# A change to a kernel

A Trainium2 kernel in raw Bass. Each change is traced through the code before it is run; then its result is given, and at the end why.

## The inputs

From the reference program:

~~~python
kernel_name = 'mk_macaron_d2_jaxref_r8_a08d59'
~~~

The reference program's inputs, by name, type and shape:

~~~text
L0_attn_x: float32 [8, 256, 256]
L0_attn_W_in: float32 [1024, 256]
L0_attn_conv_w: float32 [512, 4]
L0_attn_conv_b: float32 [512]
L0_attn_Wx: float32 [160, 512]
L0_attn_dt_ln_w: float32 [128]
L0_attn_b_ln_w: float32 [16]
L0_attn_c_ln_w: float32 [16]
L0_attn_Wdt: float32 [512, 128]
L0_attn_dt_bias: float32 [512]
L0_attn_A: float32 [512, 16]
L0_attn_D: float32 [512]
L0_attn_Wout: float32 [256, 512]
L0_ffn_gate_w: float32 [16, 256]
L0_ffn_w13: float32 [16, 352, 256]
L0_ffn_w2: float32 [16, 256, 176]
L0_ffn_sw13: float32 [704, 256]
L0_ffn_sw2: float32 [256, 352]
L1_attn_Wq: float32 [256, 256]
L1_attn_bq: float32 [256]
L1_attn_Wk: float32 [256, 256]
L1_attn_bk: float32 [256]
L1_attn_Wv: float32 [256, 256]
L1_attn_bv: float32 [256]
L1_attn_Wo: float32 [256, 256]
L1_attn_bo: float32 [256]
L1_ffn_SU_ug: float32 [256]
L1_ffn_SU_dp: float32 [1024]
L1_ffn_Wscale_ug: float32 [2048]
L1_ffn_Wscale_dp: float32 [256]
L1_ffn_W_up: float32 [1024, 256]
L1_ffn_W_gate: float32 [1024, 256]
L1_ffn_W_down: float32 [256, 1024]
~~~

## The kernel

This version passes the check below. Parts that the changes do not touch are left out, as marked.

~~~python
from contextlib import ExitStack
import numpy as np
import concourse.bass as bass
from concourse import mybir
F32 = mybir.dt.float32
F32R = mybir.dt.float32r
ALU = mybir.AluOpType
ACT = mybir.ActivationFunctionType
AX_X = mybir.AxisListType.X
P = 128
BATCH, SEQ, HID = 8, 256, 256
TOK = BATCH * SEQ
TILES = TOK // P
CHUNK = 512
# ... lines 15 to 29 left out
class Sem:
    def __init__(self, k, name, per=0, credit=0, passes=0, total=0):
        self.per, self.key = per, k.kind + name
        key = self.key
        if key in k.used:
            self.sem, self.base = k.used[key]
        else:
            self.sem, self.base = k.ctx.enter_context(k.nc.semaphore(key)), credit
            if credit:
                k.credits.append(self)
        k.used[key] = self.sem, self.base + (total or passes * per)
    def at(self, count, it=0):
        v = it * self.per + (count + self.base)
        assert not isinstance(v, int) or v > 0, (self.key, count, it)
        return v
class Kern:
    def __init__(self, nc, ctx):
        self.nc, self.ctx, self.kind, self.credits, self.used = nc, ctx, "", [], {}
        self.base = 20480
        self.psum = ctx.enter_context(nc.psum_tensor("psum", [P, 8, 512], F32))
        self.X = self.keep("X", [P, TILES, HID])
# ... lines 51 to 61 left out
        self.nm = self.keep("mean_rstd", [P, 2, 2])
        self.half = self.keep("minus_half", [P, 16])
        self.gw = self.keep("gate_w_raw", [P, KB, NEXP])
        self.gwp = self.keep("gate_w_parts", [P, KB, 2 * NEXP], F32R)
        self.lgT = self.keep("logitsT_parts", [2 * NEXP, CHUNK])
        self.fold = self.keep("add_parts", [2 * NEXP, NEXP])
        self.lg = self.keep("logits", [P, TILES, NEXP])
        self.ex = self.keep("exps", [P, TILES, NEXP])
        self.mx = self.keep("top8", [P, TILES, 8])
        self.rest = self.keep("not_chosen", [P, TILES, NEXP])
        self.red = self.keep("row_stats", [P, TILES])
# ... lines 73 to 79 left out
    def at(self, name, shape, dt, off):
        return self.nc.alloc_sbuf_tensor_at(name, list(shape), dt, offset=off)
    def keep(self, name, shape, dt=F32):
        t = self.at(name, shape, dt, self.base)
        self.base += -(-4 * int(np.prod(shape[1:])) // 32) * 32
        return t
# ... lines 86 to 96 left out
    at = tile * P
# ... lines 98 to 114 left out
class Tail:
# ... lines 116 to 171 left out
    def bank(self, p=1):
# ... lines 173 to 189 left out
    def pe(self, e, c, slot):
        k, p = self.k, slot // 2
        if slot in (0, 2) and self.back:
            if slot == 0:
                e.wait_ge(self.src_ready.sem, self.src_ready.at(1, c))
            elif not self.two:
# ... lines 196 to 219 left out
    def act(self, e, c, slot):
        k, p = self.k, slot // 2
        if slot in (0, 2) and c < self.by_act:
            e.wait_ge(self.s_rs.sem, self.s_rs.at(p + 1, c))
            for j in range(2):
                m = e.activation(k.xst[:, p, j, :], k.X[:, c * 4 + 2 * p + j, :], ACT.Identity,
                                 bias=k.nm[:, p, j:j + 1], scale=k.rs[:, p, j:j + 1])
            m.then_inc(self.s_xs.sem, 1)
        if slot in (1, 3) and not self.last:
            e.wait_ge(self.s_fw.sem, self.s_fw.at(p + 1, c))
            e.activation(k.xH[:, :, bass.ds(c * CHUNK + p * 256, 256)],
                         self.bank(p).rearrange("p (k t) -> p k t", k=KB), ACT.Copy).then_inc(self.s_xH.sem, 1)
# ... lines 232 to 242 left out
        for kb in range(KB):
# ... lines 244 to 261 left out
    def keep_logits(self, e, c, bank):
        e.wait_ge(self.r_lgT.sem, self.r_lgT.at(1, c))
        e.activation(self.k.lgT[:], bank[0:2 * NEXP, :], ACT.Copy).then_inc(self.r_lgTs.sem, 1)
# ... lines 265 to 268 left out
    def gates_hi(self, e, c, bank):
        e.wait_ge(self.r_cT.sem, self.r_cT.at(1, c))
        e.activation(self.k.gate[:, bass.ds(c * CHUNK, CHUNK)], bank[0:NEXP, :], ACT.Copy).then_inc(self.r_cH.sem, 1)
    def choose(self, e, c, bank, part=None):
        k, t = self.k, 4 * self.n
        n = [(0, 2, 3 + 2 * t)[part or 0]]
# ... lines 275 to 277 left out
        def step(ins, wait=True):
# ... lines 279 to 282 left out
        if part in (None, 0):
            over = red.unsqueeze(2).broadcast_to([P, t, NEXP])
            e.wait_ge(self.r_lg.sem, self.r_lg.at(1, c))
            logits = bank[:, 0:t * NEXP].rearrange("p (j x) -> p j x", j=t)
            step(e.tensor_reduce(red, logits, AX_X, ALU.max))
            step(e.tensor_tensor(lg, logits, over, ALU.subtract), wait=(part is None))
        if part == 0:
            return
        if part in (None, 1):
# ... lines 292 to 298 left out
            for j in range(t):
                if j == 0:
                    k.own(e)
                step(e.match_replace(rest[:, j, :], mx[:, j, :], ex[:, j, :], 0.0), wait=(part is None and j == t - 1))
        if part == 1:
# ... lines 304 to 306 left out
        step(e.tensor_reduce(all6, lg, AX_X, ALU.add))
        step(e.tensor_scalar(all6, all6, 1e-20, None, ALU.add))
        step(e.reciprocal(inv, all6))
        step(e.tensor_tensor(lg, lg, inv.unsqueeze(2).broadcast_to([P, t, NEXP]), ALU.mult))
        assert n[0] == self.r_v.per, n[0]
    def store_gates(self, e, table, chunks=range(NCH)):
        for c in chunks:
            cols = slice(c * CHUNK, (c + 1) * CHUNK)
            e.wait_ge(self.r_cH.sem, self.r_cH.at(1, c))
            e.dma_start(table[:, cols], self.k.gate[:, cols]).then_inc(self.r_gd[c].sem, 16)
        for c in chunks:
            e.wait_ge(self.r_gd[c].sem, self.r_gd[c].at(16))
    def sync(self, e):
# ... lines 320 to 323 left out
        for p in range(2):
            e.wait_ge(self.s_add.sem, self.s_add.at(p + 1, NCH - 1))
            rows = slice((TILES - 4 + 2 * p) * P, (TILES - 2 + 2 * p) * P)
# ... lines 327 to 329 left out
    def pool(self, e, c, slot):
        if slot in (0, 2) and not self.last:
# ... lines 332 to 336 left out
            if c < self.by_act:
                e.tensor_tensor(k.rs[:, p, :], k.rs[:, p, :], k.half[:, 0:2], ALU.pow).then_inc(self.s_pw.sem, 1)
                e.wait_ge(self.s_pw.sem, self.s_pw.at(2 * p + 1, c))
                e.tensor_tensor(k.nm[:, p, :], k.mv[:, p, :, 0], k.rs[:, p, :], ALU.mult).then_inc(self.s_pw.sem, 1)
                e.wait_ge(self.s_pw.sem, self.s_pw.at(2 * p + 2, c))
                e.tensor_scalar(k.nm[:, p, :], k.nm[:, p, :], -1.0, None, ALU.mult).then_inc(self.s_rs.sem, 1)
# ... lines 343 to 375 left out
    def low(self, e, c, p):
# ... lines 377 to 380 left out
        cols = bass.ds(c * CHUNK + p * 256, 256)
        e.tensor_tensor(k.xL[:, :, cols], self.bank(p).rearrange("p (k t) -> p k t", k=KB),
                        k.xH[:, :, cols].bitcast(F32), ALU.subtract).then_inc(self.s_xL.sem, 1)
    def both(self, e, c, p):
        k, cols = self.k, bass.ds(c * CHUNK + p * 256, 256)
        e.wait_ge(self.s_fw.sem, self.s_fw.at(p + 1, c))
        e.tensor_copy(k.xH[:, :, cols], self.bank(p).rearrange("p (k t) -> p k t", k=KB)).then_inc(self.s_xH.sem, 1)
# ... lines 388 to 398 left out
class Glu:
    WCOLS = 2 * KB * P + HID
    PIECES = 5
# ... lines 402 to 412 left out
    def __init__(self, k, tag, sizes, pack, gates, before, tail, handed=False):
# ... lines 414 to 419 left out
        self.before, self.tail = before, tail
        k.kind = "glu_"
        self.steps = [(g, c, t) for g, n in enumerate(sizes) for c in range(NCH) for t in range(n)]
        self.index = {at: j for j, at in enumerate(self.steps)}
        self.N = N = len(self.steps)
# ... lines 425 to 471 left out
    def used(self, n):
        for g, size in enumerate(self.sizes):
# ... lines 474 to 501 left out
    def piece(self, e, j):
# ... lines 503 to 506 left out
        at, cols = i % self.PIECES, slice(c * CHUNK, (c + 1) * CHUNK)
# ... lines 508 to 513 left out
        for lo, hi, x in cuts:
            row = ones if x is None else table[x, cols]
            e.dma_start(self.gp[lo:hi, at, :], row.partition_broadcast(hi - lo)).then_inc(self.s_gp[at].sem, 16)
    def sync(self, e, meanwhile=None):
        if self.guest:
            self.clear(e)
        elif self.prev:
# ... lines 521 to 543 left out
    def gu(self, e, j):
# ... lines 545 to 552 left out
        cols = slice(c * CHUNK, (c + 1) * CHUNK)
        for half in range(2):
            for kb in range(KB):
                w = slice((half * KB + kb) * P, (half * KB + kb + 1) * P)
                m = three(e, k.psum[:, b + half, :], self.wH[slot][:, w], self.wL[slot][:, w],
                          k.xH[:, kb, cols], k.xL[:, kb, cols], kb == 0, kb == KB - 1)
            m.then_inc((self.s_gu if half else self.s_gs).sem, 1)
    def down(self, e, j):
# ... lines 561 to 564 left out
        w, slot, end = slice(2 * KB * P, 2 * KB * P + HID), self.tile(j) % self.G, t == self.sizes[g] - 1
        for n in range(4):
            rows = slice(n * P, (n + 1) * P)
# ... lines 568 to 613 left out
    def split_hi(self, e, n):
# ... lines 615 to 620 left out
        e.activation(self.wH[t][:], self.raw[:, r, :], ACT.Copy).then_inc(self.s_wH.sem, 1)
# ... lines 622 to 632 left out
    def scalar(self, e):
# ... lines 634 to 636 left out
        for j in range(self.N):
# ... lines 638 to 648 left out
            e.activation(self.hH[:, b, :], self.hb[:, b, :], ACT.Copy).then_inc(self.s_hH.sem, 1)
# ... lines 650 to 656 left out
            elif self.hands and j == self.N - 2:
# ... lines 658 to 660 left out
        elif not (self.hands or self.lends):
            self.tail.final(self.tail.act, e, self.next and self.next.lead_act)
    def take(self, e, n):
# ... lines 664 to 669 left out
        for p in range(2):
            if by_half and p == 0:
                e.wait_ge(self.s_half.sem, self.s_half.at(1))
            elif by_half:
# ... lines 674 to 680 left out
    def vector(self, e):
# ... lines 682 to 685 left out
        for j in range(self.N):
# ... lines 687 to 728 left out
            elif self.hands and j == self.N - 2:
# ... lines 730 to 733 left out
        elif not (self.hands or self.lends):
            self.tail.final(self.tail.dve, e, self.next and self.next.lead_dve)
class Entry:
# ... lines 737 to 753 left out
    def pe(self, e, j):
        t, ps = self.tail, self.k.psum
# ... lines 756 to 760 left out
        if j in self.LOGITS:
# ... lines 762 to 765 left out
            elif c:
# ... lines 767 to 779 left out
        t, ps = self.tail, self.k.psum
# ... lines 781 to 815 left out
    def dve_late(self, e, j):
# ... lines 817 to 822 left out
        for part in range(3):
            if j - part in self.TURN:
                c = self.TURN[j - part]
                t.choose(e, c, self.bank(c), part)
# ... lines 827 to 833 left out
class Reentry(Entry):
# ... lines 835 to 837 left out
    def pe(self, e, j):
# ... lines 839 to 841 left out
        elif j + 2 < self.PAIRS:
# ... lines 843 to 851 left out
class Scan:
    UNITS = 2 * NST
    N = NCH * UNITS
# ... lines 855 to 868 left out
    def __init__(self, k, tag, ins, before, tail, table):
        self.k, self.ins, self.before, self.tail, self.table = k, ins, before, tail, table
        k.kind = tag
        self.s_load, self.s_wh, self.s_wl = Sem(k, "load"), Sem(k, "wh"), Sem(k, "wl")
        self.s_one, self.s_zero, self.s_diag = Sem(k, "one"), Sem(k, "zero"), Sem(k, "diag")
# ... lines 874 to 877 left out
        self.s_ms, self.s_ln, self.s_rt, self.s_nm = Sem(k, "ms"), Sem(k, "ln"), Sem(k, "rt"), Sem(k, "nm")
# ... lines 879 to 890 left out
        for q in range(self.N):
            it = self.job(q)
# ... lines 893 to 898 left out
        self.sq = [new(f"squares{i}", [n, CHUNK]) for i, n in enumerate(self.NORM)]
        self.wt = [new(f"weighted{i}", [n, CHUNK]) for i, n in enumerate(self.NORM)]
# ... lines 901 to 910 left out
        at = a.off
# ... lines 912 to 916 left out
        self.hp = new("conv_in", [P, 2, 2, SEQ + KCONV - 1])
# ... lines 918 to 939 left out
    def job(self, q):
        c, r = divmod(q, self.UNITS)
        name, ahead, *half = self.JOBS.get(r, (None, 0))
        if c == NCH - 1 and r in self.LAST:
            name, ahead, *half = self.LAST[r]
        if c == 0 and r in self.START:
            name, ahead, *half = self.START[r]
        part = half[0] if half else None
        return (name, c + ahead, part) if name and 0 <= c + ahead < NCH else None
# ... lines 949 to 984 left out
    def early(self, e):
        e.wait_ge(self.s_load.sem, 16 * self.LOADS)
        w, step = self.raw.shape[1] // 4, self.PACE
        for n in range(4):
            if n % 2 == 0:
                e.wait_ge(self.prev.s_hL.sem, self.prev.s_hL.at(step + 1))
                step += 1
            e.tensor_copy(self.wH[:, n * w:(n + 1) * w], self.raw[:, n * w:(n + 1) * w]).then_inc(self.s_wh.sem, 1)
        e.wait_ge(self.s_wh.sem, self.s_wh.at(4))
        for n in range(4):
            if n % 2 == 0:
                e.wait_ge(self.prev.s_hL.sem, self.prev.s_hL.at(step + 1))
                step += 1
            e.tensor_tensor(self.wL[:, n * w:(n + 1) * w], self.raw[:, n * w:(n + 1) * w],
                            self.wH[:, n * w:(n + 1) * w].bitcast(F32), ALU.subtract).then_inc(self.s_wl.sem, 1)
        e.memset(self.mean[0][:], 1.0 / RANK).then_inc(self.s_one.sem, 1)
        e.memset(self.eps[:], EPS).then_inc(self.s_one.sem, 1)
        e.memset(self.hp[:, :, :, 0:KCONV - 1], 0.0).then_inc(self.s_one.sem, 1)
        for m in range(IB):
            e.wait_ge(self.prev.s_hL.sem, self.prev.s_hL.at(step + 1))
            step += 1
            for tap in range(KCONV):
                e.tensor_scalar(self.taps[:, m, tap, :], self.k.ident[:], self.cw[:, m, tap:tap + 1], None,
                                ALU.mult).then_inc(self.s_diag.sem, 1)
        for m in range(IB):
            e.tensor_scalar(self.Dd[:, m, :], self.k.ident[:], self.D[:, m:m + 1], None,
                            ALU.mult).then_inc(self.s_diag.sem, 1)
    def pool(self, e):
        def inputs(q):
# ... lines 1014 to 1021 left out
            e.tensor_tensor(self.st[q % self.NBUF][:], self.dtu[:, 2 * h:2 * h + 2, :],
                            self.Bs[:, q % self.RING, :].unsqueeze(1).broadcast_to([P, 2, CHUNK]),
# ... lines 1024 to 1059 left out
    def lost(self, e, c, h):
        b, m = 2 * c + h, slice(2 * h, 2 * h + 2)
# ... lines 1062 to 1064 left out
    def step(self, e, c, h):
        b, m = 2 * c + h, slice(2 * h, 2 * h + 2)
# ... lines 1067 to 1069 left out
    def times_u(self, e, c, h):
        b, m = 2 * c + h, slice(2 * h, 2 * h + 2)
# ... lines 1072 to 1080 left out
    def first_steps(self, e):
        m = slice(0, 2)
# ... lines 1083 to 1092 left out
    def vacant(self, e, prior):
# ... lines 1094 to 1099 left out
        elif name[0] == "h":
            e.wait_ge(self.s_hp.sem, self.s_hp.at(4 * c + i + 1))
        elif name[0] == "v":
            e.wait_ge(self.s_u.sem, self.s_u.at(4 * c + i + 1))
        elif name[0] == "g":
            e.wait_ge(self.s_sg.sem, self.s_sg.at(4 * c + i + 1))
        elif name[0:2] == "xp":
            e.wait_ge(self.s_xw.sem, self.s_xw.at(2 * c + i + 1))
        elif name[0:2] == "ms":
            e.wait_ge(self.s_ln.sem, self.s_ln.at(2 * c + i + 1))
        elif name[0:2] == "dt":
            e.wait_ge(self.s_relu.sem, self.s_relu.at(4 * c + i + 1))
        elif name[0:3] == "out":
            e.wait_ge(self.tail.s_add.sem, self.tail.s_add.at(i + 1, c))
        elif name[0:2] == "ln":
            e.wait_ge(self.tail.s_xL.sem, self.tail.s_xL.at(i + 1, c))
    def tensor(self, e):
        k, ps = self.k, self.k.psum
        def project(c, m, bank):
            cols = slice(c * CHUNK, (c + 1) * CHUNK)
            self.before.ready(e, c)
            for kb in range(KB):
                w = slice(kb * 2 * IN + m * P, kb * 2 * IN + (m + 1) * P)
                x = three(e, ps[:, bank, :], self.wH[:, w], self.wL[:, w], k.xH[:, kb, cols], k.xL[:, kb, cols],
                          kb == 0, kb == KB - 1)
            return x
        def conv(c, m, bank, part):
            e.wait_ge(self.s_hp.sem, self.s_hp.at(4 * c + m + 1))
            for tap in range(2 * part, 2 * part + 2):
                x = e.matmul(ps[:, bank, :].rearrange("p (s t) -> p s t", s=2), self.taps[:, m, tap, :],
                             self.hp[:, m % 2, :, tap:tap + SEQ], start=(tap == 0), stop=(tap == KCONV - 1))
            if part:
                x.then_inc(self.s_cv.sem, 1)
        def x_proj(c, i, bank, part):
            a, n = ((0, RANK), (RANK, 2 * NST))[i]
            for ib in range(2 * part, 2 * part + 2):
# ... lines 1136 to 1138 left out
            if part:
# ... lines 1140 to 1148 left out
        def output(c, p, bank, part):
            e.wait_ge(self.s_yg.sem, self.s_yg.at(2 * c + 2))
            for j in range(2) if part is None else (part,):
                rows = slice((2 * p + j) * P, (2 * p + j + 1) * P)
# ... lines 1153 to 1156 left out
        def job(it, bank):
            name, c, part = it
            if part != 1:
                self.vacant(e, self.prior[name, c])
            i = int(name[-1])
            if name[0] == "h":
                project(c, i, bank).then_inc(self.s_hin.sem, 1)
            elif name[0] == "g":
                project(c, IB + i, bank).then_inc(self.s_gin.sem, 1)
            elif name[0] == "v":
                conv(c, i, bank, part)
            elif name[0:2] == "xp":
                x_proj(c, i, bank, part)
            elif name[0:2] == "ms":
                mean(c, i, bank)
            elif name[0:2] == "dt":
                times(c, i, bank)
            elif name[0:3] == "out":
                output(c, i, bank, part)
            else:
                self.tail.home = ps[:, bank, :]
                self.tail.pe(e, c, 2 * i + 1)
                self.tail.home = None
        def begin():
# ... lines 1181 to 1186 left out
            for ib in range(IB):
                e.wait_ge(self.s_u.sem, self.s_u.at(ib + 1))
                for i, (a, n) in enumerate(((0, RANK), (RANK, 2 * NST))):
# ... lines 1190 to 1202 left out
            e.matmul(ps[:, self.BANK, :], self.pick[:, 0:1].broadcast_to([P, P]), self.bc[:, 0, :], start=True,
                     stop=True).then_inc(self.s_b0.sem, 1)
            e.wait_ge(self.s_relu.sem, self.s_relu.at(2))
        def spread(q):
# ... lines 1207 to 1210 left out
            e.matmul(ps[:, 6, :], self.pick[:, x:x + 1].broadcast_to([P, P]), self.bc[:, c % 2, :], start=True,
# ... lines 1212 to 1214 left out
        for q in range(self.N):
# ... lines 1216 to 1227 left out
            if self.job(q):
                job(self.job(q), self.BANK)
# ... lines 1230 to 1234 left out
        for i, bank in enumerate(self.ENDS):
            job((f"out{i}", NCH - 1, None), bank)
        if not self.next:
            self.tail.final(self.tail.pe, e)
    def scalar(self, e):
        k, ps = self.k, self.k.psum
# ... lines 1241 to 1243 left out
        def first_tap(i):
            e.wait_ge(self.s_hp.sem, self.s_hp.at(i + 1))
            e.activation(self.u(0, i).rearrange("p (s t) -> p s t", s=2), self.hp[:, i % 2, :, 0:SEQ], ACT.Copy,
                         scale=self.cw[:, i, 0:1]).then_inc(self.s_tap0.sem, 1)
        def weighted(c, i, bank):
            e.activation(self.wt[i][:], ps[0:self.NORM[i], bank, :], ACT.Copy,
                         scale=self.lnw[i][:]).then_inc(self.s_xw.sem, 1)
        def take(it, bank):
# ... lines 1252 to 1256 left out
            if name[0] == "h":
# ... lines 1258 to 1260 left out
                e.activation(self.hp[:, i % 2, :, KCONV - 1:], ps[:, bank, :].rearrange("p (s t) -> p s t", s=2),
                             ACT.Copy).then_inc(self.s_hp.sem, 1)
            elif name[0] == "v":
# ... lines 1264 to 1272 left out
            elif name[0] == "g":
# ... lines 1274 to 1278 left out
            elif name[0:2] == "xp":
# ... lines 1280 to 1289 left out
            elif name[0:2] == "ms":
# ... lines 1291 to 1295 left out
            elif name[0:2] == "dt":
# ... lines 1297 to 1304 left out
            elif name[0:2] == "ln":
# ... lines 1306 to 1308 left out
        def log(c, h):
# ... lines 1310 to 1313 left out
            e.activation(self.t[:], self.ax[:], ACT.Copy, bias=1.0).then_inc(self.s_w.sem, 1)
# ... lines 1315 to 1318 left out
            if b:
                e.wait_ge(self.s_l.sem, self.s_l.at(b + 1))
                e.activation(self.t[:], self.t[:], ACT.Copy, bias=-1.0).then_inc(self.s_w1.sem, 1)
# ... lines 1322 to 1335 left out
        def rows_hi(c):
# ... lines 1337 to 1339 left out
            e.activation(self.bc[0:2 * NST, c % 2, :], self.wt[1][:], ACT.Copy).then_inc(self.s_bH.sem, 1)
        e.wait_ge(self.s_one.sem, self.s_one.at(3))
        self.prev.freed(e)
        for it, bank in ((("h0", 0), 0), (("h1", 0), 1), (("v0", 0), None), (("h2", 0), 2), (("v1", 0), None),
                         (("h3", 0), 3), (("v2", 0), None), (("v3", 0), None)):
# ... lines 1345 to 1358 left out
        for q in range(self.N):
# ... lines 1360 to 1362 left out
            if q and self.job(q - 1):
                take(self.job(q - 1), self.BANK)
# ... lines 1365 to 1376 left out
    def vector(self, e):
        k, ps = self.k, self.k.psum
        def convolve(i):
# ... lines 1380 to 1382 left out
            for tap in range(1, KCONV):
                x, w = self.hp[:, i % 2, :, tap:tap + SEQ], self.cw[:, i, tap:tap + 1]
# ... lines 1385 to 1394 left out
        def weigh(q):
# ... lines 1396 to 1398 left out
            e.tensor_tensor(st[:], st[:], ps[:, 6, :].unsqueeze(1).broadcast_to([P, 2, CHUNK]), ALU.mult).then_inc(self.s_z.sem, 1)
        def gate(c, h):
            b, m = 2 * c + h, slice(2 * h, 2 * h + 2)
# ... lines 1402 to 1406 left out
        def add(c, p, bank=self.BANK):
# ... lines 1408 to 1418 left out
        for b in range(2):
            e.tensor_copy(self.bc[64:P, b, :], self.eye[64:P, 0:1].broadcast_to([64, CHUNK]))
# ... lines 1421 to 1437 left out
        e.tensor_tensor(self.st[0][:], self.dtu[:, 0:2, :], ps[:, self.BANK, :].unsqueeze(1).broadcast_to([P, 2, CHUNK]),
# ... lines 1439 to 1458 left out
class Attention:
    UNITS = 8
    N = NCH * UNITS
# ... lines 1462 to 1466 left out
    def __init__(self, k, tag, ins, before, tail, rows, fixed):
        self.k, self.ins, self.before, self.tail = k, ins, before, tail
        self.rows, self.fixed = rows, fixed
        k.kind = tag
        self.s_load, self.s_wh, self.s_wl = Sem(k, "load"), Sem(k, "wh"), Sem(k, "wl")
        self.s_fix, self.s_kept, self.s_fill = Sem(k, "fix"), Sem(k, "kept"), Sem(k, "fill")
        self.s_one, self.s_bo = Sem(k, "one"), Sem(k, "bo")
        self.s_in, self.s_hi, self.s_lo = Sem(k, "in"), Sem(k, "hi"), Sem(k, "lo")
# ... lines 1475 to 1484 stand in the diff
        for c in range(NCH):
            for u in range(self.UNITS):
                for slot in range(2):
                    job = self.job(c, u, slot)
                    if job and job[0][0:2] != "ln":
                        self.prior[job], last = last, job
# ... lines 1491 to 1493 left out
        self.pt = new("pT", [P, 2, 3, CHUNK])
        self.p0, self.p1 = new("p0", [P, 3, 4, P]), new("p1", [P, 3, 4, SEQ])
# ... lines 1496 to 1508 left out
        self.mask, self.one = new("mask", [P, P], F32R), new("ident_r", [P, P], F32R)
# ... lines 1510 to 1512 left out
        self.nm = new("neg_max", [P, 3, 8])
# ... lines 1514 to 1522 left out
    def job(self, c, u, slot):
        name, ahead = self.JOBS.get((u, slot), (None, 0))
        if not name or name == "v1" and c == 0 or name == "out1" and c == 0 or c + ahead >= NCH:
            return None
        return name, c + ahead
# ... lines 1528 to 1531 left out
    def head(self, y, g):
        half, x = y // 2, 2 * g + y % 2
        return slice(64 * half, 64 * half + self.ROWS), x
    def weight(self, which, kb):
        at = (which * KB + kb) * HID
        return self.wH[:, at:at + HID], self.wL[:, at:at + HID]
    def read(self, e):
        e.wait_ge(self.s_pv.sem, self.s_pv.at(self.N))
# ... lines 1540 to 1543 left out
    def guest(self, part, e, c, slot):
        tail, c = self.norm_of(c)
        tail.home = self.k.psum[:, self.NORM, :]
        {"pe": tail.pe, "both": tail.both}[part](e, c, slot)
        tail.home = None
    def load(self, e):
        i = self.ins
        for n, w in enumerate(("Wq", "Wk", "Wv", "Wo")):
            e.dma_start(self.raw[:, n * KB * HID:(n + 1) * KB * HID], i[w]).then_inc(self.s_load.sem, 16)
        for dst, name in ((self.mraw, "mask"), (self.bq, "bq"), (self.bk, "bk"), (self.bv, "bv"), (self.fix[0], "fixed")):
            e.dma_start(dst[:], i[name]).then_inc(self.s_load.sem, 16)
        e.dma_start(self.bo[:], i["bo"].partition_broadcast(P)).then_inc(self.s_load.sem, 16)
    def sync(self, e):
# ... lines 1557 to 1564 left out
        for kb in range(KB):
            for half in range(2):
                r = 64 * half + 3 * HD
                e.dma_start(self.st[0][r:r + 2, kb, :, :].bitcast(F32),
                            self.fixed[0][32:34, :].unsqueeze(1).broadcast_to([2, 4, CHUNK])
# ... lines 1570 to 1574 left out
        for c in range(NCH):
            for kb in range(KB):
                n = KB * c + kb
                for i in range(2):
                    e.wait_ge(self.s_lo.sem, self.s_lo.at(2 * n + i + 1))
                    for part, tile in enumerate((self.stH, self.stL)):
                        e.dma_start(self.rows[part, i, c, kb * P:(kb + 1) * P, :],
                                    tile[:, i, :].bitcast(F32)).then_inc(self.s_row[i].sem, 16)
# ... lines 1583 to 1589 stand in the diff
                            at = 64 * half + r
                            e.dma_start(self.st[i][at:at + HD, kb, :, :].bitcast(F32), src[half]).then_inc(self.s_stack[i][kb].sem, 16)
        if self.tail.last:
            self.tail.sync(e)
    def pool(self, e):
        def bias(c):
            e.wait_ge(self.before.s_xs.sem, self.before.s_xs.at(2, c))
            x = self.k.X[:, 4 * c:4 * c + 4, :]
            e.tensor_tensor(x, x, self.bo[:].unsqueeze(1).broadcast_to([P, 4, HID]), ALU.add).then_inc(self.s_bo.sem, 1)
        def divide(n):
            e.wait_ge(self.s_rec.sem, self.s_rec.at(n + 1))
            r = n % 3
            for at, p, w in ((0, self.p0[:, r, :, :], P), (4, self.p1[:, r, :, :], SEQ)):
                m = e.tensor_tensor(p, p, self.rec[:, r, at:at + 4].unsqueeze(2).broadcast_to([P, 4, w]), ALU.mult)
# ... lines 1604 to 1619 left out
    def vacant(self, e, job):
        name, c = self.prior[job]
# ... lines 1622 to 1624 left out
        elif name in ("v0", "v1"):
# ... lines 1626 to 1631 left out
    def project(self, e, name, c, bank):
        k, which, kb = self.k, "qk".index(name[0]), int(name[1])
        cols = slice(c * CHUNK, (c + 1) * CHUNK)
        self.before.ready(e, c)
        for b in range(KB):
            wH, wL = (w[:, kb * P:(kb + 1) * P] for w in self.weight(which, b))
            m = three(e, k.psum[:, bank, :], wH, wL, k.xH[:, b, cols], k.xL[:, b, cols], b == 0, b == KB - 1)
# ... lines 1639 to 1647 left out
    def tensor(self, e):
        k, ps = self.k, self.k.psum
        def values(c, p, bank):
            self.before.ready(e, c)
            for j in range(2):
                cols = slice(c * CHUNK + (2 * p + j) * P, c * CHUNK + (2 * p + j + 1) * P)
                for b in range(KB):
                    m = three(e, ps[:, bank, j * HID:(j + 1) * HID], k.xH[:, b, cols], k.xL[:, b, cols],
                              *self.weight(2, b), j == 0 and b == 0, j == 1 and b == KB - 1)
            m.then_inc(self.s_vp.sem, 1)
        def output(c, p):
            e.wait_ge(self.s_oL.sem, self.s_oL.at(4 * c + p + 3))
            for j in range(2):
                cols = slice((2 * p + j) * P, (2 * p + j + 1) * P)
                for b in range(KB):
                    m = three(e, ps[:, self.BANK, j * HID:(j + 1) * HID], self.oH[:, b, cols], self.oL[:, b, cols],
                              *self.weight(3, b), j == 0 and b == 0, j == 1 and b == KB - 1)
            m.then_inc(self.s_out.sem, 1)
        def job(c, u, slot):
            it = self.job(c, u, slot)
            if not it:
                return
            self.vacant(e, it)
            name, c = it
            n = int(name[-1])
            if name[0] in "qk":
                self.project(e, name, c, self.BANK)
            elif name[0] == "v":
                values(c, n, self.BANK)
            else:
                output(c, n)
# ... lines 1679 to 1685 stand in the diff
            c, kb, b, g = self.unit(n)
            if n % 4 == 0:
                for i in range(2):
                    e.wait_ge(self.s_stack[i][kb].sem, self.s_stack[i][kb].at(96 * (c + 1)))
            if n:
                e.wait_ge(self.s_eA.sem, self.s_eA.at(n))
            q, kk = self.st
# ... lines 1693 to 1732 stand in the diff
                    elif x % 2:
                        block = self.p1[:, n % 3, 2 * t + x // 2, 0:P]
                    else:
                        block = self.p0[:, n % 3, 2 * t + x // 2, :]
                    m = e.transpose(ps[:, 3 + t, x * P:(x + 1) * P], block, k.ident[:])
                m.then_inc(self.s_T.sem, 1)
        def weigh(n):
            c, kb, b, g = self.unit(n)
            e.wait_ge(self.s_v.sem, self.s_v.at(2 * c + b + 1))
            if n > 1 and g == 0:
                e.wait_ge(self.s_oL.sem, self.s_oL.at(n // 2))
# ... lines 1744 to 1752 stand in the diff
                        m = e.matmul(ps[at:at + 32, 6, 0:SEQ], v, self.pt[:, n % 2, x // 2, x % 2 * SEQ:(x % 2 + 1) * SEQ],
                                     start=(g == 0), stop=False)
                    else:
                        m = e.matmul(ps[at:at + 32, 6, P:SEQ], v, self.pt[:, n % 2, 2, x * P:(x + 1) * P],
                                     start=False, stop=(g == 1))
            m.then_inc(self.s_pv.sem, 1)
        e.wait_ge(self.s_fill.sem, self.s_fill.at(16 * 6 * KB))
        scores(0)
        self.project(e, "q1", 0, 3)
        self.project(e, "k1", 0, 4)
        scores(1)
        self.prev.taken(e, NCH - 1)
        values(0, 0, 5)
        values(0, 1, self.BANK)
        for n in range(self.N):
            c, u = divmod(n, self.UNITS)
            if n + 2 < self.N:
                scores(n + 2)
            guest = norm(c, u, n)
            if n == 0:
                e.wait_ge(self.s_lo.sem, self.s_lo.at(4))
                e.wait_ge(self.s_v.sem, self.s_v.at(1))
            turn(n, (0, 1) if guest else (0, 1, 2), guest)
            if n:
                weigh(n - 1)
            job(c, u, 1)
            if guest:
                turn(n, (2,), guest)
        weigh(self.N - 1)
        self.next.gu(e, 0)
        c = NCH - 1
        self.vacant(e, ("out1", c))
        output(c, 1)
    def beside_act(self, e, j):
        W = KB * HID
        if j == 12:
            e.wait_ge(self.s_load.sem, self.s_load.at(16 * self.LOADS))
            e.activation(self.wH[:, 0:W], self.raw[:, 0:W], ACT.Copy, scale=HD ** -0.5)
        if j == 13:
            e.activation(self.wH[:, W:], self.raw[:, W:], ACT.Copy).then_inc(self.s_wh.sem, 1)
# ... lines 1793 to 1796 left out
    def beside_dve(self, e, j):
        W = KB * HID
        if j == 13:
            e.wait_ge(self.s_load.sem, self.s_load.at(16 * self.LOADS))
            e.tensor_scalar(self.bqs[:], self.bq[:], HD ** -0.5, None, ALU.mult)
            e.tensor_copy(self.mask[:], self.mraw[:])
            e.tensor_copy(self.one[:], self.k.ident[:])
# ... lines 1804 to 1818 left out
        n, i, kb = self.block(name, c), "qk".index(name[0]), int(name[1])
# ... lines 1820 to 1826 left out
        n, i, kb = self.block(name, c), "qk".index(name[0]), int(name[1])
# ... lines 1828 to 1831 left out
    def scalar(self, e):
        k, ps = self.k, self.k.psum
        def values_out(c, p, bank):
            e.wait_ge(self.s_vp.sem, self.s_vp.at(2 * c + p + 1))
            if c:
                e.wait_ge(self.s_pv.sem, self.s_pv.at(8 * c - 2 + 2 * p))
# ... lines 1838 to 1840 left out
            e.activation(v, ps[:, bank, :].rearrange("p (a z d) -> p a z d", z=2, d=HD), ACT.Copy).then_inc(self.s_v.sem, 1)
        def out_hi(m):
            c, kb, b, _ = self.unit(2 * m + 1)
            e.wait_ge(self.s_pv.sem, self.s_pv.at(2 * m + 2))
            if c:
                e.wait_ge(self.s_out.sem, self.s_out.at(2 * c - 1 + b))
            e.activation(self.oH[:, kb, b * SEQ:(b + 1) * SEQ], ps[:, 6, 0:SEQ], ACT.Identity,
                         bias=self.bv[:, kb:kb + 1]).then_inc(self.s_oH.sem, 1)
        def job(c, u, slot):
            it = self.job(c, u, slot)
            if not it:
                return
            name, c = it
            n = int(name[-1])
            if name[0] in "qk":
                self.rows_hi(e, name, c, self.BANK)
            elif name[0] == "v":
# ... lines 1858 to 1882 stand in the diff
        self.rows_hi(e, "q1", 0, 3)
        self.rows_hi(e, "k1", 0, 4)
        exps(1, 0)
        exps(1, 1)
        values_out(0, 0, 5)
        values_out(0, 1, self.BANK)
        for n in range(self.N):
            c, u = divmod(n, self.UNITS)
            if n + 2 < self.N:
                exps(n + 2, 0)
# ... lines 1893 to 1906 stand in the diff
        k, ps = self.k, self.k.psum
        def out_lo(m):
            c, kb, b, _ = self.unit(2 * m + 1)
            e.wait_ge(self.s_oH.sem, self.s_oH.at(m + 1))
            at = slice(b * SEQ, (b + 1) * SEQ)
            e.scalar_tensor_tensor(self.oL[:, kb, at], ps[:, 6, 0:SEQ], self.bv[:, kb:kb + 1],
# ... lines 1913 to 1918 left out
        def job(c, u, slot):
            it = self.job(c, u, slot)
            if not it:
                return
            name, c = it
            n = int(name[-1])
            if name[0] in "qk":
                self.rows_lo(e, name, c, self.BANK)
            elif name[0:3] == "out":
                add(c, n)
# ... lines 1929 to 1951 stand in the diff
                tail.stats(e, tc, u // 4)
            if u in (1, 5):
                tail.norm(e, tc, u // 4)
        first(0)
        second(0)
# ... lines 1957 to 1961 left out
        for n in range(self.N):
            c, u = divmod(n, self.UNITS)
            if n + 1 < self.N:
                recip(n + 1)
            if n + 2 < self.N:
                first(n + 2)
            if n + 2 < self.N:
# ... lines 1969 to 1975 stand in the diff
            if n == self.N - 2:
                self.next.early_lo(e, 0)
        self.next.early_lo(e, 1)
        out_lo(self.N // 2 - 1)
        add(NCH - 1, 1)
class Prep:
# ... lines 1982 to 2024 left out
    def tensor(self, e, n):
        if n == 0:
            e.wait_ge(self.s_load.sem, 16 * 7)
        elif n <= self.NB:
# ... lines 2029 to 2039 left out
    def scalar(self, e, n):
        e.wait_ge(self.s_mm.sem, self.s_mm.at(n + 1))
        if n < self.NB:
            if n >= 2:
                e.wait_ge(self.s_bf.sem, self.s_bf.at(2 * n - 2))
            e.activation(self.t1[:, n % 2, :], self.k.psum[:, 7, :], ACT.Copy).then_inc(self.s_ev.sem, 1)
            return
        for b in range(2):
            at = 4 * (n - self.NB) + 2 * b
            m = e.activation(self.d[0][:, at:at + 2, :].rearrange("p a f -> p (a f)"),
                             self.k.psum[:, self.BANKS[b], :], ACT.Copy)
        m.then_inc(self.s_ev.sem, 1)
    def sums(self, e, n):
# ... lines 2053 to 2062 left out
        for kb, op in enumerate((ALU.add, ALU.subtract)):
# ... lines 2064 to 2066 left out
        for kb in range(KB):
# ... lines 2068 to 2071 left out
    def pool(self, e):
        step = self.PACE
        e.wait_ge(self.s_ev.sem, self.s_ev.at(self.NB + 2))
        for stage, h in enumerate((1, 2, 4)):
# ... lines 2076 to 2080 left out
            for to, op in enumerate((ALU.add, ALU.subtract)):
                e.wait_ge(self.moe.s_hL.sem, self.moe.s_hL.at(step + 1))
                step += 1
                for x in range(2):
                    rows, cols = (slice(x * n, (x + 1) * n), slice(0, f)) if h < 4 else (slice(0, 1), slice(x * f, (x + 1) * f))
                    e.tensor_tensor(b[:, rows, to, cols], a[:, rows, 0, cols], a[:, rows, 1, cols],
# ... lines 2087 to 2095 left out
        for t in range(0, FFN_TILES, 2):
# ... lines 2097 to 2099 left out
            e.tensor_tensor(self.d[1][:, t:t + 2, :], self.d[1][:, t:t + 2, :],
                            self.cd[:].unsqueeze(1).broadcast_to([P, 2, HID]), ALU.mult).then_inc(self.s_d.sem, 1)
def program(nc, ins, out, stages=6):
    with ExitStack() as ctx:
# ... lines 2104 to 2109 left out
        rows = nc.dram_tensor("attn_rows", [2, 2, NCH, HID, CHUNK], F32, kind="Internal").ap()
# ... lines 2111 to 2161 left out
        def _(e):
# ... lines 2163 to 2166 left out
            parts[1].early(e)
# ... lines 2168 to 2190 left out
def layout(inputs):
# ... lines 2192 to 2233 left out
    fixed[:HEADS] = np.tile(-slopes[:, None] * (SEQ - 1 - np.arange(SEQ, dtype=f32))[None, :], (1, 2))
    fixed[32:] = 1.0
    out["fixed"] = fixed
    out["mask"] = np.where(np.arange(P)[None, :] > np.arange(P)[:, None], MASKED, 0.0).astype(f32)
# ... lines 2238 to 2248 left out
def kernel(**inputs):
# ... lines 2250 to 2255 left out
    out = nc.dram_tensor("out", [BATCH, SEQ, HID], F32, kind="ExternalOutput").ap()
    program(nc, ins, out)
    return run_bass_kernel_spmd(nc, [arrays], core_ids=[0]).results[0]["out"]
~~~

## The check

Each version is built for the chip and then run in the instruction-level simulator with its race detector on. The run must end, and the outputs must be finite and agree with the reference within bounds. A version can fail by a data race, a semaphore race, a deadlock, NaN or inf, wrong values, a read of memory that it has not written, or a refusal by the build. The simulator fills memory that was never written with NaN and refuses most reads of bytes that still belong to an earlier tile.

## Change 1, to the kernel above

~~~diff
--- before.py
+++ after.py
@@ -1475,10 +1475,9 @@
         self.s_row = [Sem(k, f"row{i}") for i in range(2)]
         self.s_stack = [[Sem(k, f"stack{i}_{kb}") for kb in range(KB)] for i in range(2)]
         self.s_SA, self.s_S, self.s_nA, self.s_nB = Sem(k, "SA"), Sem(k, "S"), Sem(k, "nA"), Sem(k, "nB")
-        self.s_left = Sem(k, "left")
         self.s_eA, self.s_exp, self.s_rec = Sem(k, "eA"), Sem(k, "exp"), Sem(k, "rec")
         self.s_p, self.s_T = Sem(k, "p"), Sem(k, "T")
-        self.s_pt01, self.s_pt2, self.s_pv = Sem(k, "pt01"), Sem(k, "pt2"), Sem(k, "pv")
+        self.s_pt, self.s_pv = [Sem(k, f"pt{t}") for t in range(3)], Sem(k, "pv")
         self.s_vp, self.s_v = Sem(k, "vp"), Sem(k, "v")
         self.s_oH, self.s_oL, self.s_out = Sem(k, "oH"), Sem(k, "oL"), Sem(k, "out")
         self.prior, last = {}, ("v1", 0)
@@ -1583,7 +1582,7 @@
                 for i in range(2):
                     e.wait_ge(self.s_row[i].sem, self.s_row[i].at(32 * (n + 1)))
                     if c and i == 0:
-                        e.wait_ge(self.s_S.sem, self.s_S.at(8 * (c - 1) + 4 * kb + 4))
+                        e.wait_ge(self.s_S.sem, self.s_S.at(16 * (c - 1) + 8 * kb + 8))
                     for part, r in zip(((0, 1, 0), (0, 0, 1))[i], (0, HD, 2 * HD)):
                         src = self.rows[part, i, c, kb * P:(kb + 1) * P, :].rearrange("(m h d) t -> h d m t", h=2, d=HD)
                         for half in range(2):
@@ -1679,7 +1678,7 @@
         def norm(c, u, n):
             it = self.job(c, u, 0)
             if it:
-                e.wait_ge(self.s_pt2.sem, self.s_pt2.at(n))
+                e.wait_ge(self.s_pt[2].sem, self.s_pt[2].at(n))
                 self.guest("pe", e, it[1], 2 * int(it[0][-1]) + 1)
             return it
         def scores(n):
@@ -1693,40 +1692,37 @@
             def early(y):
                 r, x = self.head(y, g)
                 return e.matmul(ps[:, 0, y * P:(y + 1) * P], q[r, kb, x, b * SEQ:b * SEQ + P],
-                                kk[r, kb, x, b * SEQ:b * SEQ + P], start=False, stop=(y == 3))
+                                kk[r, kb, x, b * SEQ:b * SEQ + P], start=False, stop=(y % 2 == 1))
             def late(y):
                 r, x = self.head(y, g)
                 return e.matmul(ps[:, 1 + y // 2, y % 2 * SEQ:(y % 2 + 1) * SEQ], q[r, kb, x, b * SEQ + P:(b + 1) * SEQ],
                                 kk[r, kb, x, b * SEQ:(b + 1) * SEQ], start=(y % 2 == 0), stop=False)
-            def masked():
-                e.matmul(ps[:, 0, :].rearrange("p (x t) -> p x t", x=4), self.one[:],
-                         self.mask[:].unsqueeze(1).broadcast_to([P, 4, P]), start=True, stop=False)
-            masked()
+            def masked(bank, cols, start):
+                return e.matmul(ps[:, bank, :].rearrange("p (x t) -> p x t", t=P)[:, cols, :], self.one[:],
+                                self.mask[:].unsqueeze(1).broadcast_to([P, 2, P]), start=start, stop=not start)
+            masked(0, slice(2, 4), True)
             if n:
                 e.wait_ge(self.s_exp.sem, self.s_exp.at(n))
+            early(2)
+            late(0)
+            early(3).then_inc(self.s_SA.sem, 1)
+            late(1)
+            masked(1, slice(1, 4, 2), False).then_inc(self.s_S.sem, 1)
+            e.wait_ge(self.s_SA.sem, self.s_SA.at(2 * n + 1))
+            masked(0, slice(0, 2), True)
             early(0)
             late(2)
-            early(1).then_inc(self.s_left.sem, 1)
+            early(1).then_inc(self.s_SA.sem, 1)
             late(3)
-            late(0)
-            e.wait_ge(self.s_left.sem, self.s_left.at(n + 1))
-            early(2)
-            late(1)
-            early(3).then_inc(self.s_SA.sem, 1)
-            for y in range(2):
-                m = e.matmul(ps[:, 1 + y, :].rearrange("p (x t) -> p x t", x=2)[:, :, P:], self.one[:],
-                             self.mask[:].unsqueeze(1).broadcast_to([P, 2, P]), start=False, stop=True)
-            m.then_inc(self.s_S.sem, 1)
+            masked(2, slice(1, 4, 2), False).then_inc(self.s_S.sem, 1)
         def turn(n, groups, norm):
             e.wait_ge(self.s_p.sem, self.s_p.at(n + 1))
             if norm and 2 in groups:
                 tail, tc = self.norm_of(norm[1])
                 e.wait_ge(tail.s_xL.sem, tail.s_xL.at(int(norm[0][-1]) + 1, tc))
             for t in groups:
-                if n and t < 2:
-                    e.wait_ge(self.s_pt01.sem, self.s_pt01.at(2 * n - 1 + t))
-                elif n:
-                    e.wait_ge(self.s_pt2.sem, self.s_pt2.at(n))
+                if n:
+                    e.wait_ge(self.s_pt[t].sem, self.s_pt[t].at(n))
                 for x in range(4):
                     if t == 2:
                         block = self.p1[:, n % 3, x, P:]
@@ -1744,9 +1740,9 @@
             for t in range(2):
                 for x in range(4):
                     if t == 0 and x % 2 == 0:
-                        e.wait_ge(self.s_pt01.sem, self.s_pt01.at(2 * n + x // 2 + 1))
+                        e.wait_ge(self.s_pt[x // 2].sem, self.s_pt[x // 2].at(n + 1))
                     elif x == 0:
-                        e.wait_ge(self.s_pt2.sem, self.s_pt2.at(n + 1))
+                        e.wait_ge(self.s_pt[2].sem, self.s_pt[2].at(n + 1))
                     v = self.v[:, 2 * b + t, 4 * kb + x, g * HD:(g + 2) * HD]
                     at = 32 * x
                     if t == 0:
@@ -1858,25 +1854,27 @@
                 values_out(c, n, self.BANK)
         def exps(n, part):
             if part == 0:
-                e.wait_ge(self.s_nA.sem, self.s_nA.at(n + 1))
                 if n >= 3:
                     e.wait_ge(self.s_T.sem, self.s_T.at(3 * n - 6))
                     e.wait_ge(self.s_rec.sem, self.s_rec.at(n - 2))
-                for x in range(4):
+                for x in (2, 3, 0, 1):
+                    if x % 2 == 0:
+                        e.wait_ge(self.s_nA.sem, self.s_nA.at(2 * n + (1 if x else 2)))
                     m = e.activation(self.p0[:, n % 3, x, :], ps[:, 0, x * P:(x + 1) * P], ACT.Exp,
                                      bias=self.nm[:, n % 3, x:x + 1], accum_out=self.sum[:, n % 3, x:x + 1])
                 m.then_inc(self.s_eA.sem, 1)
                 return
-            e.wait_ge(self.s_nB.sem, self.s_nB.at(n + 1))
             for x in range(4):
+                if x % 2 == 0:
+                    e.wait_ge(self.s_nB.sem, self.s_nB.at(2 * n + x // 2 + 1))
                 m = e.activation(self.p1[:, n % 3, x, :], ps[:, 1 + x // 2, x % 2 * SEQ:(x % 2 + 1) * SEQ], ACT.Exp,
                                  bias=self.nm[:, n % 3, 4 + x:5 + x], accum_out=self.sum[:, n % 3, 4 + x:5 + x])
             m.then_inc(self.s_exp.sem, 1)
-        def keep(n, t):
-            e.wait_ge(self.s_T.sem, self.s_T.at(3 * n + t + 1))
+        def keep(n):
+            e.wait_ge(self.s_T.sem, self.s_T.at(3 * n + 1))
             if n > 1:
                 e.wait_ge(self.s_pv.sem, self.s_pv.at(n - 1))
-            e.activation(self.pt[:, n % 2, t, :], ps[:, 3 + t, :], ACT.Copy).then_inc(self.s_pt01.sem, 1)
+            e.activation(self.pt[:, n % 2, 0, :], ps[:, 3, :], ACT.Copy).then_inc(self.s_pt[0].sem, 1)
         self.prev.freed(e)
         exps(0, 0)
         exps(0, 1)
@@ -1893,14 +1891,12 @@
                 exps(n + 2, 1)
             if n == self.N - 2:
                 self.next.early_hi(e, 0)
-                keep(n, 0)
-                keep(n, 1)
+                keep(n)
             if n and n % 2 == 0:
                 out_hi(n // 2 - 1)
             job(c, u, 1)
             if n != self.N - 2:
-                keep(n, 0)
-                keep(n, 1)
+                keep(n)
         self.next.early_hi(e, 1)
         out_hi(self.N // 2 - 1)
     def vector(self, e):
@@ -1929,23 +1925,25 @@
             elif name[0:2] == "ln":
                 self.guest("both", e, c, n)
         def first(n):
-            e.wait_ge(self.s_SA.sem, self.s_SA.at(n + 1))
-            e.tensor_reduce(self.nm[:, n % 3, 0:4], ps[:, 0, :].rearrange("p (x t) -> p x t", x=4), AX_X,
-                            ALU.max, negate=True).then_inc(self.s_nA.sem, 1)
+            for i, x in enumerate((2, 0)):
+                e.wait_ge(self.s_SA.sem, self.s_SA.at(2 * n + i + 1))
+                e.tensor_reduce(self.nm[:, n % 3, x:x + 2], ps[:, 0, x * P:(x + 2) * P].rearrange("p (x t) -> p x t", x=2),
+                                AX_X, ALU.max, negate=True).then_inc(self.s_nA.sem, 1)
         def second(n):
-            e.wait_ge(self.s_S.sem, self.s_S.at(n + 1))
-            e.tensor_reduce(self.nm[:, n % 3, 4:8], ps[:, 1:3, :].rearrange("p b (x t) -> p (b x) t", x=2), AX_X,
-                            ALU.max, negate=True).then_inc(self.s_nB.sem, 1)
+            for i in range(2):
+                e.wait_ge(self.s_S.sem, self.s_S.at(2 * n + i + 1))
+                e.tensor_reduce(self.nm[:, n % 3, 4 + 2 * i:6 + 2 * i], ps[:, 1 + i, :].rearrange("p (x t) -> p x t", x=2),
+                                AX_X, ALU.max, negate=True).then_inc(self.s_nB.sem, 1)
         def recip(n):
             e.wait_ge(self.s_exp.sem, self.s_exp.at(n + 1))
             if n >= 3:
                 e.wait_ge(self.s_p.sem, self.s_p.at(n - 2))
             e.reciprocal(self.rec[:, n % 3, :], self.sum[:, n % 3, :]).then_inc(self.s_rec.sem, 1)
-        def keep(n):
-            e.wait_ge(self.s_T.sem, self.s_T.at(3 * n + 3))
+        def keep(n, t):
+            e.wait_ge(self.s_T.sem, self.s_T.at(3 * n + t + 1))
             if n > 1:
                 e.wait_ge(self.s_pv.sem, self.s_pv.at(n - 1))
-            e.tensor_copy(self.pt[:, n % 2, 2, :], ps[:, 5, :]).then_inc(self.s_pt2.sem, 1)
+            e.tensor_copy(self.pt[:, n % 2, t, :], ps[:, 3 + t, :]).then_inc(self.s_pt[t].sem, 1)
         def norm(c, u):
             tail, tc = self.norm_of(c - 1)
             if u in (0, 4):
@@ -1969,7 +1967,8 @@
                 second(n + 2)
             norm(c, u)
             job(c, u, 0)
-            keep(n)
+            keep(n, 1)
+            keep(n, 2)
             if n and n % 2 == 0:
                 out_lo(n // 2 - 1)
             job(c, u, 1)
~~~

### Trace

1. The hunks in order.
 - Semaphores: `s_left`, `s_pt01` and `s_pt2` go. `s_pt[0..2]` comes in, three for three.
 - DMA of the stacks: the wait on `s_S` becomes `16*(c-1)+8*kb+8`.
 - `norm` on PE: waits `s_pt[2]`.
 - `scores`: bank 0 is done in two halves (blocks 2,3, then 0,1), each opened by a `masked` with start. Banks 1 and 2 get separate masks. `s_SA` and `s_S` now rise twice per n.
 - `turn`, `weigh`: per-t waits on `s_pt[t]`.
 - `exps`: block order 2,3,0,1, with waits on `s_nA` and `s_nB` per pair.
 - ACT `keep`: only t=0 (bank 3).
 - DVE `first`, `second`: two reductions each. DVE `keep` copies t=1,2 (banks 4, 5).

2. Counts of `s_S`. Each n gives two increments, on `masked(1, ...)` and `masked(2, ...)`. For c=1, kb=0 the wait is 8, which is n=0..3 complete. For c=1, kb=1 it is 16, n=0..7. For c=3, kb=1 it is 48, n=0..23. With eight units per chunk and four per kb, this covers exactly the users of that stack half. PE matmuls complete in program order, so the last increment of n also covers the `early` reads. This count is sound.

3. Counts of `s_nA`. DVE issues x=2 after `s_SA` 2n+1 and x=0 after 2n+2. ACT waits 2n+1 for x=2 and 2n+2 for x=0 (`1 if x else 2`). For n=0 that is 1 and 2, for n=10 it is 21 and 22, for n=31 it is 63 and 64. `nm` columns 2:4 are written first and are the ones ACT reads first. For `s_nB`, ACT waits 2n+1 at x=0 and 2n+2 at x=2. DVE writes 4:6 and then 6:8, and ACT reads 4+x. These match.

4. Are all transposed groups copied before use? ACT `keep(n)` waits `s_T` 3n+1 and copies bank 3. DVE `keep(n,1)` waits 3n+2 for bank 4, and `keep(n,2)` waits 3n+3 for bank 5. `weigh(n)` waits `s_pt[0]`, then `s_pt[1]`, at n+1 for x=0 and x=2, and `s_pt[2]` at t=1. The overwrite of `pt[:, n % 2]` waits `s_pv` n-1, meaning weigh(n-2) is finished. `turn(n)` waits `s_pt[t]` at n before it rewrites bank 3+t. Each of the three has one incrementing engine, so no foreign increment can satisfy a wait.

5. Could the moved copy deadlock? At n with a guest, PE waits `s_pt[2]` at n, which DVE `keep(n-1,2)` gave a trip earlier. PE then runs the guest and turn(n,(0,1)), then weigh(n-1). That needs `s_pt[t]` at n, all from trip n-1. DVE `keep(n,1)` needs only turn(n,(0,1)). `keep(n,2)` needs turn 2, the same value 3n+3 that the former DVE `keep` waited for at the same place. In `scores`, PE waits `s_SA` 2n+1, raised by its own earlier `early(3)`. No cycle appears.

6. Accumulation in bank 0. `masked(0, slice(2, 4), True)` clears the written bits of the whole bank and writes columns 256:512. `early(2)` and `early(3)` add there. After `s_SA` reaches 2n+1, `masked(0, slice(0, 2), True)` clears the bits again, but per the Trainium skill's PSUM page the data stays. Columns 256:512 get no more adds, so their values hold, and `early(0)`, `early(1)` add onto 0:256. In bank 1, `late(0)` starts, `late(1)` overwrites clear bits, and the mask adds on blocks 1 and 3, which are columns 128:256 and 384:512, as in the old `[:, :, P:]`. Bank 2 is alike. The arithmetic is correct.

7. Row tiles. `head` puts y=0,1 at partition 0 and y=2,3 at 64. In the first half `early(2)`, `early(3)` (rows 64) go to bank 0 while `late(0)`, `late(1)` (rows 0) go to bank 1. In the second half rows 0 write bank 0 only after `s_SA` 2n+1, the completion of `early(3)`, and `late(2)`, `late(3)` use bank 2. The wait that replaces `s_left` therefore keeps the two row tiles apart in bank 0.

8. Who else uses bank 0 once `s_SA` is 2n+1? For n=0 the value 1 releases two engines at once. DVE runs `tensor_reduce(self.nm[:, n % 3, x:x + 2], ps[:, 0, 256:512] ...)`. PE passes `e.wait_ge(self.s_SA.sem, self.s_SA.at(2 * n + 1))` and issues `masked(0, slice(0, 2), True)`, writing `ps[:, 0, 0:256]` on all 128 partitions. Is anything between them? The PE wait names only its own matmul. No wait on `s_nA` stands before the mask, `early(0)` or `early(1)`. The columns are disjoint, but bank and quadrants are the same. The skill's PSUM page says a TensorE write with a VectorE read of one bank and quadrant collides even at disjoint columns, and must be guarded by bank. In the old code `s_SA` rose only at the last write to bank 0, so this overlap did not exist.

9. ACT and bank 0. After `s_nA` 2n+1, ACT reads blocks 2 and 3 with `ACT.Exp`. PE may still be at `early(0)` or `early(1)`, and after `s_SA` 2n+2 DVE reduces blocks 0 and 1. ACT's reads of blocks 2,3 are ordered with neither. Middle trip n=10: `s_SA` 21 admits DVE and the PE mask, `s_nA` 21 admits ACT, and `s_SA` 22 admits DVE again. Last trip n=31: 63, 63, 64 behave the same.

10. Is the bank free at the next n? The unit's first mask stands behind `s_eA` at n, given after all four exponentials, the last two of which follow both reductions. That boundary is closed. Banks 1 and 2 are also clean: the first `s_S` increment comes after bank 1's last write, the second half of `scores` writes only banks 0 and 2, and ACT on bank 1 sits beside DVE on bank 2.

11. Weighing. Counts, accumulation, buffer reuse and progress all close. The open item is bank 0: from `scores(0)` on, a DVE read and PE writes are released by the same semaphore value with no order between them, and ACT reads add two more unordered pairs. Values would stay right if only bytes mattered, so the remaining chance of passing lies in a detector that looks at bytes rather than banks. The forecast is a PSUM bank conflict, first between `masked(0, slice(0, 2), True)` or `early(0)` and the first reduction.

Verdict before the run: it fails with a data race (chance of passing: 24 in 100).

### Result

The version failed with a data race.

~~~text
PsumBankConflict: PSUM bank conflict (core 0): PE WRITE(psum) and the earlier DVE READ(psum) both use PSUM bank 0, partitions 0-31, and nothing orders them: the earlier instruction is DVE instruction #1523 and engine PE is only synchronized with DVE instructions through #1520.
Prior Instruction I-6586 : DVE TensorReduce wait:S[attn_SA]>=1 out=[dt.float32@attn_neg_max_190_set+2:[[24, 128], [1, 2]]] in=[dt.float32@psum_set+256:[[4096, 128], [128, 2], [1, 128]]] op=AluOpType.max axis=AxisListType.X negate=True  update:S[attn_nA]++1
Current Instruction I-18450 :  PE Matmult wait:S[attn_SA]>=1 out=[dt.float32@psum_set:[[4096, 128], [1, 256]]] in=[dt.float32r@attn_mask_183_set:[[128, 128], [0, 2], [1, 128]], dt.float32r@attn_ident_r_184_set:[[128, 128], [1, 128]]] start_tensor_calc=True stop_tensor_calc=False tile_size=(128, 128) tile_position=(0, 0) 
~~~

## Trying a fix

Step 8 found this fault: at n=0, I-6586 and I-18450 both wait only for attn_SA>=1, so PE's mask meets the reduction in bank 0. The mask needs `s_nA` 2n+1 first; step 9's ACT reads need `s_nA` 2n+2.

~~~diff
--- before.py
+++ after.py
@@ -1710,4 +1710,5 @@
             masked(1, slice(1, 4, 2), False).then_inc(self.s_S.sem, 1)
             e.wait_ge(self.s_SA.sem, self.s_SA.at(2 * n + 1))
+            e.wait_ge(self.s_nA.sem, self.s_nA.at(2 * n + 1))
             masked(0, slice(0, 2), True)
             early(0)
@@ -1858,7 +1859,6 @@
                     e.wait_ge(self.s_T.sem, self.s_T.at(3 * n - 6))
                     e.wait_ge(self.s_rec.sem, self.s_rec.at(n - 2))
+                e.wait_ge(self.s_nA.sem, self.s_nA.at(2 * n + 2))
                 for x in (2, 3, 0, 1):
-                    if x % 2 == 0:
-                        e.wait_ge(self.s_nA.sem, self.s_nA.at(2 * n + (1 if x else 2)))
                     m = e.activation(self.p0[:, n % 3, x, :], ps[:, 0, x * P:(x + 1) * P], ACT.Exp,
                                      bias=self.nm[:, n % 3, x:x + 1], accum_out=self.sum[:, n % 3, x:x + 1])
~~~

Bank 0 now passes from PE to DVE, back to PE, to DVE, then to ACT, and `s_eA` closes the cycle. PE's new wait could deadlock, but `recip(n - 1)`, which stands before `first(n)`, needs `s_exp` n, which PE has already awaited. The left-out DVE lines before the loop likely hold `first(1)` and need nothing later from PE. A hidden fault around the moved bank 4 copy remains possible. Chance of passing: 85 in 100.

The patched version passed the check.

The run confirms that the two edits together pass; the version was not run on a chip, and the `exps` edit was not tested alone. The patch cures the fault. It gives up PE's second half beside the first reduction, and ACT's early start on blocks 2 and 3; the split reductions stay. The kept `s_SA` wait in `scores` is now implied by the `s_nA` wait. What the forecast says of the left-out DVE lines was a guess.

## Why change 1 failed

The deciding rule, in the message and in step 8, is bank × quadrant: disjoint columns do not separate two engines.

A chip would be harmed if the two overlap: the skill page measured this pair raising `PSUM_COLLISION`, status 1004, and colliding readers mostly getting wrong data. No version was run on a chip.

The trace in hindsight. The forecast was right, and step 8 decided it.

The result settles the doubt left in step 11, whether the detector judges bytes or banks: it judges banks. Step 9's further pairs, ACT reads of blocks 2 and 3 against PE `early(0)` or `early(1)` and against DVE's second reduction, follow from the code; the run stopped before showing them. The patched version has neither, since ACT waits for `s_nA` 2n+2, which follows both reductions and, through `s_SA` 2n+2, `early(1)`.

Steps 2 and 3 recount correctly, for instance `s_S` 8, 16 and 48, and `s_nA` 21 and 22 at n=10.

To carry over. When a semaphore that announced a finished PSUM bank is made to rise halfway, check whether its producer writes that bank again, and order each reader against those writes, and against another engine's reads, by bank × quadrant, not by columns.
